# A change to a kernel

A Trainium2 kernel in raw Bass. Each change is traced through the code before it is run; then its result is given, and at the end why.

## The inputs

From the reference program:

~~~python
kernel_name = 'mk_flamingo_gated_d1_seqx_r4_f37d0c'
~~~

The reference program's inputs, by name, type and shape:

~~~text
x: float32 [32, 128, 256]
ctx_1024: float32 [32, 128, 256]
g_xattn: float32 [1]
g_ffn: float32 [1]
L0_xattn_w_q: float32 [256, 256]
L0_xattn_b_q: float32 [256]
L0_xattn_w_k: float32 [256, 256]
L0_xattn_b_k: float32 [256]
L0_xattn_w_v: float32 [256, 256]
L0_xattn_b_v: float32 [256]
L0_xattn_w_o: float32 [256, 256]
L0_xattn_b_o: float32 [256]
L0_ffn_W1: float32 [8, 256, 1024]
L0_ffn_b1: float32 [8, 1024]
L0_ffn_W2: float32 [8, 1024, 256]
L0_ffn_b2: float32 [8, 256]
L0_ffn_Wr: float32 [256, 8]
L0_ffn_br: float32 [8]
~~~

## The kernel

This version passes the check below. Parts that the changes do not touch are left out, as marked.

~~~python
import concourse.bass as bass
from concourse import mybir
from contextlib import ExitStack
F32 = mybir.dt.float32
F32R = mybir.dt.float32r
F16 = mybir.dt.float16
BF16 = mybir.dt.bfloat16
I32 = mybir.dt.int32
ALU = mybir.AluOpType
ACT = mybir.ActivationFunctionType
AX = mybir.AxisListType.X
ADD_ALL = bass.bass_isa.ReduceOp.add
MAX_ALL = bass.bass_isa.ReduceOp.max
P = 128
B, S, D = 32, 128, 256
T = B * S
HEADS, DK = 16, 16
KC = D // P
H = 1024
HC = H // P
E = 8
GT = 2
NG = B // GT
# ... lines 24 to 30 left out
TILE = 2 * P
REG = T + TILE
ROW = D + E + 8
MAIN_TILES = (2 * T + E * (TILE - 1)) // TILE
ALL_TILES = E * T // TILE
# ... lines 36 to 41 stand in the diff
    def __call__(self, ins):
        self.k += 1
        ins.then_inc(self.sem, 1)
        self.eng.wait_ge(self.sem, self.k)
    def later(self, ins):
        self.k += 1
        ins.then_inc(self.sem, 1)
    def wait(self):
        self.eng.wait_ge(self.sem, self.k)
    def restart(self):
        if self.k:
            self.eng.sem_clear(self.sem)
        self.k = 0
def there(g):
    return 0 <= g < NG if isinstance(g, int) else True
def bass_flamingo(nc, x, ctx_in, g_xattn, g_ffn, w_q, b_q, w_k, b_k, w_v, b_v, w_o, b_o,
                  W1, b1, W2, b2, Wr, br, out):
    xs_dram = nc.dram_tensor("token_rows", [E * REG + TILE, ROW], F32, kind="Internal").ap()
    w_dram = nc.dram_tensor("split_weights", [E, 2, P, 2 * 2048], F16, kind="Internal").ap()
    with ExitStack() as stack:
        def sb(name, shape, dt=F32):
            return stack.enter_context(nc.sbuf_tensor(name, shape, dt))
        def sem(name):
            return stack.enter_context(nc.semaphore(name))
        wts = sb("wts", [P, E, 4 * 2048], F16)
# ... lines 67 to 71 left out
        stage = [passing[:, 4096 * i:4096 * (i + 1)].bitcast(F32) for i in range(2)]
        split = [passing[:, 8192 + 4096 * i:8192 + 4096 * (i + 1)].rearrange("p (a n) -> p a n", a=2)
                 for i in range(2)]
        ident = sb("ident", [P, P])
# ... lines 76 to 83 left out
        region0 = sb("region0", [P, 8])
        base = sb("base", [P, 8])
        mostsel = sb("mostsel", [P, GT])
# ... lines 87 to 89 left out
        power = sb("power", [P, GT])
        wscale = sb("wscale", [P, 2, 8])
        wsquares = sb("wsquares", [P, 2, 8])
# ... lines 93 to 98 stand in the diff
        experts(nc, env)
def attention_and_routing(nc, env):
# ... lines 101 to 112 stand in the diff
        def sem(name):
            return stack.enter_context(nc.semaphore(name))
        wq, wk, wv, wo = (sb(f"w{c}_sb", [P, KC, D]) for c in "qkvo")
# ... lines 116 to 141 left out
        ints = sb("ints", [P, 3, 8], I32)
        lg, mx, lgs = sb("lg", [P, GT, E]), sb("mx", [P, GT, 8]), sb("lgs", [P, GT, E])
        msk, msk16 = sb("msk", [P, GT, E]), sb("msk16", [P, GT, E], BF16)
# ... lines 145 to 151 stand in the diff
        SB = [bank[3], bank[4]]
        TB = [bank[5], bank[6]]
        OB = bank[7]
# ... lines 155 to 157 left out
        x_loaded, c_loaded, kst_ready, qst_ready, x2_stored, scattered, w_staged, w_stored = (
# ... lines 159 to 178 left out
        ex_ready, pos_psum, pos_read = sem("ex_ready"), sem("pos_psum"), sem("pos_read")
        slots_ready = sem("slots_ready")
# ... lines 181 to 187 stand in the diff
            order = [(cT_ready, 1, lambda i: i + 1), (xT_ready, 1, lambda i: i + 1),
                     (x2T_ready, -1, lambda i: 2 * i + 1), (aoT_ready, -1, lambda i: 2 * i + 2),
# ... lines 190 to 211 left out
        def arrived(eng, sems, g, par, dmas=1, ok=True):
            if ok:
                eng.wait_ge(sems[par], (g - par) * (8 * dmas) + 16 * dmas)
        def settled(eng):
            eng.sem_inc(waits_taken, 1)
# ... lines 217 to 219 left out
        with nc.Block() as block:
            @block.sync
            def _(sp):
# ... lines 223 to 226 left out
                def it(g, par, half):
# ... lines 228 to 279 left out
                    if there(g - 1):
                        sp.wait_ge(x2_ready, g * GT)
                        settled(sp)
                        sp.dma_start(group_rows(out, g - 1), x2[1 - par][:, :, :]).then_inc(x2_stored[1 - par], 16)
                        sp.wait_ge(w_low, g * 4)
                        settled(sp)
# ... lines 286 to 298 stand in the diff
                    settled(sp)
# ... lines 300 to 306 stand in the diff
                step.later(pool.memset(ident[:, :], 0.0))
                step.later(pool.memset(mask4[:, :, :], 0.0))
                step.later(pool.memset(earlier[:, :], 1.0))
                step.later(pool.memset(padrow[:, :], 0.0))
# ... lines 311 to 313 left out
                pool.iota(padrow[:, D + E:D + E + 1].bitcast(I32), pattern=[[0, 1]], base=T,
                          channel_multiplier=1).then_inc(consts, 1)
                pool.affine_select(out=ident[:, :], in_=ident[:, :], compare_op=ALU.not_equal,
                                   fill=1.0, base=0, pattern=[[-1, P]], channel_multiplier=1).then_inc(consts, 1)
                pool.affine_select(out=mask4[:, :, :], in_=mask4[:, :, :], compare_op=ALU.is_ge,
                                   fill=MASKED, base=0, pattern=[[0, 4], [-1, P]],
                                   channel_multiplier=1).then_inc(consts, 1)
                pool.affine_select(out=earlier[:, :], in_=earlier[:, :], compare_op=ALU.is_gt,
                                   fill=0.0, base=0, pattern=[[1, P]], channel_multiplier=-1).then_inc(consts, 1)
                pool.iota(ints[:, 0, :], pattern=[[1, 8]], base=0, channel_multiplier=0).then_inc(consts, 1)
                pool.iota(ints[:, 1, :], pattern=[[1, 8]], base=1, channel_multiplier=0).then_inc(consts, 1)
                pool.iota(ints[:, 2, :], pattern=[[REG, 8]], base=0, channel_multiplier=0).then_inc(consts, 1)
# ... lines 326 to 331 stand in the diff
                        if n in (1, 5) and there(g - 1):
                            b = n // 4
# ... lines 334 to 336 left out
                        if there(pg):
                            pool.wait_ge(exp_ready, pg * QUADS + q + 1)
                            settled(pool)
                            pool.affine_select(out=probs[q % 4][:, :, :], in_=probs[q % 4][:, :, :],
                                               compare_op=ALU.is_ge, fill=0.0, base=0,
                                               pattern=[[0, 4], [1, P]],
                                               channel_multiplier=-1).then_inc(probs_ready, 1)
                        if n == 5 and there(g + 1):
# ... lines 345 to 347 left out
                            pool.tensor_tensor(xb[1 - par][:, :, :], xin[1 - par][:, :, :],
                                               bo_all[:, :].unsqueeze(1).to_broadcast([P, GT, D]),
                                               ALU.add).then_inc(xb_ready, 1)
                        if n >= 4 and there(g - 2):
# ... lines 352 to 355 left out
                            pool.indirect_dma_start(
# ... lines 357 to 359 left out
                                bounds_check=E * REG - 1, oob_is_err=False).then_inc(scattered[par], 16)
                        if n == 7 and there(g):
# ... lines 362 to 364 left out
                            pool.partition_all_reduce(allsum[:, par, :], partsum[:, :], P, ADD_ALL).then_inc(w_total, 1)
                        if n == 7 and there(g + 2):
                            pool.wait_ge(var1_ready, g + 3)
                            when(pool, there(g + 1), xn_ready, g + 2)
# ... lines 369 to 374 stand in the diff
            def _(act):
                act.wait_ge(params, 16 * 16)
                act.activation(tgx[:, :], gates_in[:, 0:1], ACT.Tanh).then_inc(tanh_ready, 1)
                act.activation(tgf[:, :], gates_in[:, 1:2], ACT.Tanh).then_inc(tanh_ready, 1)
                def first_part(g, g1, par, n):
                    w, dst, ps, psum, done, restacked = (
# ... lines 381 to 387 left out
                    last.then_inc(done, 1)
                def it(g, par, half):
                    g1, p1 = g + 1, 1 - par
                    for n in range(QUADS):
# ... lines 392 to 394 left out
                        if there(pg):
# ... lines 396 to 398 left out
                            act.activation(probs[q % 4][:, :, :].rearrange("p a q -> p (a q)"), TB[q % 2][:, :],
                                           ACT.Exp, scale=float(DK) ** -0.5).then_inc(exp_ready, 1)
# ... lines 401 to 411 left out
                        if n in (2, 4) and there(g1):
                            dst, rest, left, done = ((keys, k_rest, k_left, k_second) if n == 2 else
                                                     (queries, q_rest, q_left, q_second))
                            act.wait_ge(left, g1 + 1)
                            act.activation(dst[:, 1, :, :], rest[:, :, :], ACT.Copy).then_inc(done, 1)
# ... lines 417 to 451 left out
            def _(dve):
# ... lines 453 to 464 left out
                dve.tensor_copy(ident16[:, :], ident[:, :]).then_inc(dve_consts, 1)
                step.wait()
                dve.wait_ge(tanh_ready, 2)
                dve.tensor_scalar(bo_all[:, :], bo_all[:, :], tgx[:, 0:1], None, ALU.mult).then_inc(bias_ready, 1)
                def variance(src, bn_, mv, done):
                    step(dve.bn_stats(bn_, src))
                    step(dve.bn_aggr(mv, bn_))
                    dve.tensor_scalar_add(mv[:, 1:2], mv[:, 1:2], EPS).then_inc(done, 1)
                def rest(g1, n):
                    w, dst, left, psum, first, done = ((1, keys, k_rest, PJB, k_first, k_left) if n == 1 else
# ... lines 475 to 481 left out
                    last.then_inc(done, 1)
                def third(g1, p1, n):
                    dst, left, second, done, restacked = (
# ... lines 485 to 488 left out
                    dve.tensor_tensor(dst[:, 2, :, :], left[:, :, :], dst[:, 1, :, :], ALU.subtract).then_inc(done, 1)
                def normalise(g, b):
# ... lines 491 to 495 left out
                    dve.tensor_tensor(ao[b][:, :, :], o[:, :, 0:DK],
                                      rden[:, :].unsqueeze(2).to_broadcast([P, HEADS, DK]),
                                      ALU.mult).then_inc(ao_ready, 1)
                def residual(g, b, psum, i):
# ... lines 500 to 503 left out
                    dve.scalar_tensor_tensor(out=x2[i][:, b, :], in0=psum[:, 0:D], scalar=tgx[:, 0:1],
                                             in1=xb[i][:, b, :], op0=ALU.mult, op1=ALU.add).then_inc(x2_ready, 1)
                    dve.wait_ge(x2_ready, t + 1)
                    variance(x2[i][:, b, :], bn[:, b, :], mv2[:, b, :], var2_ready)
                def norm2(g, b, i):
                    dve.wait_ge(rstd2_ready, g * GT + b + 1)
                    arrived(dve, scattered, g - 2, i, 4, there(g - 2))
                    dve.tensor_scalar(pay[i][:, b, 0:D], x2[i][:, b, :], mv2[:, b, 0:1], rs2[:, b:b + 1],
                                      ALU.subtract, ALU.mult).then_inc(xn2_ready, 1)
                def over_ranks(a):
                    return a.unsqueeze(2).to_broadcast([P, GT, 8, E])
                def it(g, par, half):
# ... lines 516 to 518 left out
                    for n in range(QUADS):
# ... lines 520 to 523 left out
                        if n == 2 and there(g - 2):
# ... lines 525 to 527 left out
                            dve.tensor_tensor(base[:, :], base[:, :], PJA[:, GT * E:GT * E + E],
                                              ALU.add).then_inc(pos_read, 1)
                        if there(g):
                            dve.wait_ge(s_psum, g * QUADS + n + 1)
                            when(dve, n >= 2 or there(g - 1), st_psum, g * QUADS + n - 1)
                            dve.tensor_reduce(rowmax[n % 2][:, :], SB[n % 2][:, :].rearrange("p (a k) -> p a k", a=4),
                                              AX, ALU.max).then_inc(max_ready, 1)
                        if n == 0 and there(g - 1):
# ... lines 536 to 539 left out
                            dve.tensor_scalar(wnow[:, p1:p1 + 1].bitcast(I32), ebits[:, :], -float(1 << 23),
                                              204.0 * (1 << 23), ALU.mult, ALU.add).then_inc(w_scaled, 1)
# ... lines 542 to 547 left out
                        if n in (2, 4, 5, 6) and there(g - 1):
# ... lines 549 to 551 left out
                            dve.scalar_tensor_tensor(out=split[p1][:, 1, c], in0=stage[p1][:, c],
                                                     scalar=wnow[:, p1:p1 + 1], in1=split[p1][:, 0, c],
                                                     op0=ALU.mult, op1=ALU.subtract).then_inc(w_low, 1)
# ... lines 555 to 565 left out
                        if n == 1 and there(g - 2):
# ... lines 567 to 578 left out
                            if True:
                                numbers = pay[par][:, :, D + E:D + E + 1].bitcast(I32)
                                step.later(dve.tensor_scalar(numbers, numbers, float(2 * GT * P), None, ALU.add))
                            step.later(dve.tensor_tensor(inv[:, :, :], rank0[:, :].unsqueeze(1).to_broadcast([P, GT, 8]),
                                                         cnt[:, :, E - 1:E].to_broadcast([P, GT, 8]), ALU.is_ge))
                            step(dve.tensor_tensor(sel[:, :, :, :], over_ranks(cm[:, :, :]),
# ... lines 585 to 592 stand in the diff
                                                     op1=ALU.add).then_inc(slots_ready, 1)
                            dve.wait_ge(slots_ready, g - 1)
                            step.later(dve.tensor_copy(all_slots[:, bass.ds((g - 2) * GT, GT), :], slots[:, :, :]))
                        if n in (2, 4) and there(g1):
                            third(g1, p1, n)
                        if n == 3 and there(g1):
                            dve.wait_ge(v_psum, g1 + 1)
                            when(dve, there(g - 1), pv_psum, g * QUADS)
                            dve.tensor_tensor(va[p1][:, :, :, 0:DK],
                                              PJB[:, :].rearrange("p (b h v) -> p b h v", b=GT, h=HEADS),
                                              bv_all[:, :].rearrange("p (h v) -> p h v", h=HEADS).unsqueeze(1)
                                              .to_broadcast([P, GT, HEADS, DK]), ALU.add).then_inc(va_ready, 1)
# ... lines 605 to 608 left out
                        if n == 7 and there(g + 2):
# ... lines 610 to 613 left out
                            step.wait()
# ... lines 615 to 617 left out
                            step.wait()
                            dve.tensor_scalar_add(mv1[:, :, 1:2], mv1[:, :, 1:2], EPS).then_inc(var1_ready, 1)
                        if n == 7 and there(g - 1):
                            dve.wait_ge(r_psum, g)
                            dve.tensor_tensor(lg[:, :, :], PJA[:, 0:GT * E].rearrange("p (b e) -> p b e", b=GT),
                                              br_all[:, :].unsqueeze(1).to_broadcast([P, GT, E]),
                                              ALU.add).then_inc(logits_read, 1)
# ... lines 625 to 629 left out
                            step.later(dve.tensor_tensor(msk[:, :, :], lg[:, :, :],
                                                         mx[:, :, 1:2].to_broadcast([P, GT, E]), ALU.is_ge))
                            dve.tensor_tensor(msk16[:, :, :], lg[:, :, :],
                                              mx[:, :, 1:2].to_broadcast([P, GT, E]), ALU.is_ge).then_inc(mask_ready, 1)
                            dve.tensor_tensor(lgs[:, :, :], lg[:, :, :], mx[:, :, 0:1].to_broadcast([P, GT, E]),
# ... lines 635 to 640 stand in the diff
                pe.wait_ge(params, 16 * 16)
                def transposes(parts, done):
                    for i, (src, n) in enumerate(parts):
                        last = pe.transpose(BT[:, i * P:(i + 1) * P], src, ident[:, :])
                    last.then_inc(done, 1)
# ... lines 646 to 649 left out
                def it(g, par, half):
                    g1, p1 = g + 1, 1 - par
                    for n in range(QUADS):
# ... lines 653 to 667 left out
                        if n == 0 and there(g - 1):
                            pe.wait_ge(aoT_ready, (g - 1) * GT + 1)
                            when(pe, there(g - 2), logits_read, g - 1)
                            product(PJA[:, 0:D], lambda k: aoT[0][:, k, :], lambda k: wo[:, k, :]).then_inc(o_psum, 1)
# ... lines 672 to 750 left out
                        if n == 4 and there(g - 1):
# ... lines 752 to 754 left out
                            product(PJB[:, 0:D], lambda k: aoT[1][:, k, :], lambda k: wo[:, k, :]).then_inc(o_psum, 1)
                        if n == 7 and there(g - 1):
# ... lines 757 to 760 left out
                            for b in range(GT):
                                last = product(PJA[:, b * E:(b + 1) * E], lambda k: x2T[:, k, b * P:(b + 1) * P],
# ... lines 763 to 773 stand in the diff
        def sem(name):
            return stack.enter_context(nc.semaphore(name))
        b2_all = sb("b2_all", [P, E, D])
        xs = [sb(f"xs{i}", [P, 2, ROW]) for i in range(4)]
        xh = [sb(f"xh{i}", [P, 2, KC, TILE], F16) for i in range(2)]
        hf = sb("hf", [P, HC, TILE])
# ... lines 780 to 806 stand in the diff
        h_psum, gelu_ready, split_ready = sem("h_psum"), sem("gelu_ready"), sem("split_ready")
        y_psum, yb_ready, yg_ready = sem("y_psum"), sem("yb_ready"), sem("yg_ready")
        dve_steps, pool_steps, waits_taken = sem("dve_steps"), sem("pool_steps"), sem("waits_taken")
        def settled(eng):
            eng.sem_inc(waits_taken, 1)
# ... lines 812 to 832 left out
        def expert_of(eng, i):
            return eng.value_load(tile_expert[0:1, bass.ds(i, 1)], min_val=0, max_val=E - 1)
        def added_value(i):
            return i * 16 + 16
# ... lines 837 to 877 stand in the diff
                        step(pool.tensor_copy(tie_idx[:, :], all_slots[:, bass.ds(t, 1), :].rearrange("p a r -> p (a r)")))
                        pool.indirect_dma_start(out=tie_row[:, :], out_offset=None, in_=xs_dram[:, :],
                                                in_offset=bass.IndirectOffsetOnAxis(ap=tie_idx[:, 0:1], axis=0)
                                                ).then_inc(ties_in, 16)
                        pool.wait_ge(ties_in, t * (16 * 7) + 16)
                        settled(pool)
                        for r in range(2, 8):
                            pool.indirect_dma_start(out=xs_dram[:, :],
                                                    out_offset=bass.IndirectOffsetOnAxis(ap=tie_idx[:, r:r + 1], axis=0),
                                                    in_=tie_row[:, :], in_offset=None, bounds_check=E * REG - 1,
                                                    oob_is_err=False).then_inc(ties_in, 16)
                        pool.wait_ge(ties_in, t * (16 * 7) + 16 * 7)
# ... lines 890 to 895 stand in the diff
                            pool.wait_ge(yg_ready, i * 2 + half + 1)
                            when(pool, half == 1 or before(i, 1), added[1 - half],
                                 added_value(i if half == 1 else i - 1))
                            settled(pool)
                            numbers = xs[m][:, half, D + E:D + E + 1].bitcast(I32)
                            pool.indirect_dma_start(
                                out=out[:, :], out_offset=bass.IndirectOffsetOnAxis(ap=numbers, axis=0),
                                in_=yg[m % 2][:, half, :], in_offset=None, compute_op=ALU.add
                                ).then_inc(added[half], 16)
                def last(tiles):
                    for half in range(2):
                        pool.wait_ge(added[half], added_value(tiles - 1))
                pipeline(pool, it, 0, MAIN_TILES)
                last(MAIN_TILES)
                ties = pool.value_load(mostint[0:1, 0:1], min_val=0, max_val=E)
                with pool.If(ties > 2):
                    pipeline(pool, it, MAIN_TILES, ALL_TILES)
# ... lines 913 to 920 stand in the diff
                        when(act, before(i + 2, 2), h_psum, (i + 1) * 4)
                        act.activation(xh[m % 2][:, 0, :, :], XT[:, :].rearrange("p (k t) -> p k t", k=KC), ACT.Copy,
# ... lines 923 to 933 left out
                    if there(0):
# ... lines 935 to 937 left out
                        for half in range(2):
                            act.activation(yg[m % 2][:, half, :], yb[m % 2][:, half, :], ACT.Copy,
                                           scale=xs[m][:, half, bass.ds(e + D, 1)]).then_inc(yg_ready, 1)
                all_tiles(act, it)
# ... lines 942 to 997 stand in the diff
                        dve.wait_ge(xhi_ready, i + 3)
                        dve.scalar_tensor_tensor(out=xh[m % 2][:, 1, :, :].rearrange("p k t -> p (k t)"),
                                                 in0=XT[:, :], scalar=X_SCALE,
                                                 in1=xh[m % 2][:, 0, :, :].rearrange("p k t -> p (k t)"),
                                                 op0=ALU.mult, op1=ALU.subtract).then_inc(xlo_ready, 1)
                    if there(1):
                        e = expert_of(dve, i + 1)
                        b = (m + 1) % 2
                        for quarter in range(4):
# ... lines 1007 to 1012 left out
                            dve.scalar_tensor_tensor(out=hh[b][:, 1, c, :].rearrange("p c t -> p (c t)"), in0=full,
                                                     scalar=hscale[:, bass.ds(e, 1)], in1=high,
                                                     op0=ALU.mult, op1=ALU.subtract).then_inc(split_ready, 1)
                    if there(0):
# ... lines 1017 to 1019 left out
                        dve.scalar_tensor_tensor(out=yb[m % 2][:, :, :],
# ... lines 1021 to 1023 left out
                                                 op0=ALU.mult, op1=ALU.add).then_inc(yb_ready, 1)
                    settled(dve)
                    step.restart()
                settled(dve)
                step.restart()
# ... lines 1029 to 1036 stand in the diff
                        expert[0] = expert[1] if m > 0 and not isinstance(i, int) else expert_of(pe, i)
                    if there(1):
                        expert[1] = expert_of(pe, i + 1)
                    if there(2):
                        pe.wait_ge(row_in[(m + 2) % 4], row_value(i + 2, (m + 2) % 4))
                        when(pe, before(i + 2, 1), xlo_ready, i + 2)
                        for k in range(KC):
                            for half in range(2):
                                at = k * TILE + half * P
                                last = pe.transpose(XT[:, at:at + P], xs[(m + 2) % 4][:, half, k * P:(k + 1) * P],
                                                    ident[:, :])
                        last.then_inc(xT_psum, 1)
                    if there(1):
# ... lines 1050 to 1055 stand in the diff
                                at = wp * 2048 + k * H + c * P
                                last = pe.matmul(HB[c // 2][:, c % 2 * TILE:(c % 2 + 1) * TILE],
                                                 wts[:, bass.ds(expert[1], 1), at:at + P], xh[b][:, xp, k, :],
# ... lines 1059 to 1107 left out
~~~

## The check

Each version is built for the chip and then run in the instruction-level simulator with its race detector on. The run must end, and the outputs must be finite and agree with the reference within bounds. A version can fail by a data race, a semaphore race, a deadlock, NaN or inf, wrong values, a read of memory that it has not written, or a refusal by the build. The simulator fills memory that was never written with NaN and refuses most reads of bytes that still belong to an earlier tile. The race detector takes semaphore waits and drains, with what follows from them, as order. Queue order serves between TensorE's matmuls and transposes, except in the row-tile case below; on another engine it does not order a compute instruction's write after an earlier compute instruction's read, whatever the distance. It also counts as data races, when nothing orders them, two engines on one PSUM bank and 32-partition quadrant, reads included; two matmuls from different row tiles of one tiling mode into one bank and quadrant; and two Pool instructions in which different Q7 cores both read or both write the same 16 partitions, the cores being counted from each operand's start partition. A wait on an engine's compute instruction covers its earlier compute instructions. Most reads of SBUF or PSUM bytes last written under another tensor's name are refused, padding included.

## Change 1, to the kernel above

~~~diff
--- before.py
+++ after.py
@@ -36,6 +36,9 @@
 EARLY = 4
 X_SCALE = 1024.0
 OFF_BIG = 1.0e6
+def load_weights(sp, wts, w_dram, e, done):
+    for layer in range(2):
+        sp.dma_start(wts[:, e, 4096 * layer:4096 * (layer + 1)], w_dram[e, layer]).then_inc(done, 16)
 class Links:
     def __init__(self, eng, sem):
         self.eng, self.sem, self.k = eng, sem, 0
@@ -93,6 +96,22 @@
         padrow = sb("padrow", [P, ROW])
         all_slots = sb("all_slots", [P, B, 8], I32)
         b1t = sb("b1t", [P, E, HC])
+        gscale, hscale, yscale = sb("gscale", [P, E]), sb("hscale", [P, E]), sb("yscale", [P, E])
+        small = sb("small", [P, 6, E])
+        smallint = sb("smallint", [P, 3, E], I32)
+        b1sq = sb("b1sq", [P, E, HC])
+        pcol, minus_T = sb("pcol", [P, 1]), sb("minus_T", [P, 2, E])
+        padidx = sb("padidx", [P, 2, E], I32)
+        most = sb("most", [P, 2])
+        mostint = sb("mostint", [P, 1], I32)
+        tile_no = sb("tile_no", [1, ALL_TILES])
+        past = sb("past", [1, ALL_TILES, E])
+        te, ts = sb("te", [1, ALL_TILES]), sb("ts", [1, ALL_TILES])
+        tile_no_int = te[:, :].bitcast(I32)
+        tile_expert, tile_row = sb("tile_expert", [1, ALL_TILES], I32), sb("tile_row", [1, ALL_TILES], I32)
+        numbers_made, pad_rows_ready, table_ready = sem("numbers_made"), sem("pad_rows_ready"), sem("table_ready")
+        b1_sums, b1_total, most_ready, most_total = sem("b1_sums"), sem("b1_total"), sem("most_ready"), sem("most_total")
+        scales_ready, weights_in = sem("scales_ready"), sem("weights_in")
         bank = [stack.enter_context(nc.psum_tensor(f"bank{i}", [P, 512], F32)) for i in range(8)]
         env = dict(locals())
         attention_and_routing(nc, env)
@@ -101,12 +120,12 @@
     (x, ctx_in, g_xattn, g_ffn, w_q, b_q, w_k, b_k, w_v, b_v, w_o, b_o, W1, b1, W2, Wr, br, out,
      xs_dram, w_dram, bank, qst, kst, ident, negident, ident16, mask4, earlier, ones16, rank1,
      rank0, ones8, region0, base, mostsel, tgx, tgf, gates_in, power, wscale, wsquares, padrow,
-     b1t, stage, split, all_slots, wts) = (env[k] for k in (
+     b1t, stage, split, all_slots, wts, tile_no_int, numbers_made, weights_in) = (env[k] for k in (
          "x", "ctx_in", "g_xattn", "g_ffn", "w_q", "b_q", "w_k", "b_k", "w_v", "b_v", "w_o", "b_o",
          "W1", "b1", "W2", "Wr", "br", "out", "xs_dram", "w_dram", "bank", "qst", "kst", "ident",
          "negident", "ident16", "mask4", "earlier", "ones16", "rank1", "rank0", "ones8", "region0",
          "base", "mostsel", "tgx", "tgf", "gates_in", "power", "wscale", "wsquares", "padrow",
-         "b1t", "stage", "split", "all_slots", "wts"))
+         "b1t", "stage", "split", "all_slots", "wts", "tile_no_int", "numbers_made", "weights_in"))
     with ExitStack() as stack:
         def sb(name, shape, dt=F32):
             return stack.enter_context(nc.sbuf_tensor(name, shape, dt))
@@ -145,7 +164,7 @@
         ex, em, esum, erec = sb("ex", [P, GT, E]), sb("em", [P, GT, E]), sb("esum", [P, GT]), sb("erec", [P, GT])
         cnt, cm, inv = sb("cnt", [P, GT, E]), sb("cm", [P, GT, E]), sb("inv", [P, GT, E])
         pos, slotf = sb("pos", [P, GT, E]), sb("slotf", [P, GT, E])
-        sel, selpos = sb("sel", [P, GT, 8, E]), sb("selpos", [P, GT, 8, E])
+        sel = sb("sel", [P, GT, 8, E])
         slots = sb("slots", [P, GT, 8], I32)
         BT = bank[0]
         PJA, PJB = bank[1], bank[2]
@@ -181,7 +200,6 @@
         w_sums, w_total, w_scaled = sem("w_sums"), sem("w_total"), sem("w_scaled")
         w_high, w_low = sem("w_high"), sem("w_low")
         mask_ready = sem("mask_ready")
-        early_weights = sem("early_weights")
         dve_consts, waits_taken = sem("dve_consts"), sem("waits_taken")
         dve_steps, pool_steps = sem("dve_steps"), sem("pool_steps")
         def bt_before(g, k):
@@ -286,13 +304,15 @@
                         e = half - (1 - par)
                         rows = w_dram[bass.ds(e, 1), 1 - par, :, :].rearrange("a p n -> p (a n)")
                         sp.dma_start(rows, split[1 - par].rearrange("p a n -> p (a n)")).then_inc(w_stored[1 - par], 16)
-                    if isinstance(g, int) and g == NG - 2:
-                        for i in range(2):
-                            arrived(sp, w_stored, 2 * (EARLY - 1) + i, i)
-                            settled(sp)
-                        for e in range(EARLY):
-                            sp.dma_start(wts[:, e, :].rearrange("p (a n) -> p a n", a=2),
-                                         w_dram[e].rearrange("a p n -> p a n")).then_inc(early_weights, 16)
+                    if isinstance(g, int) and g >= NG - 2:
+                        e = g - (NG - 2)
+                        if e == 0:
+                            for i in range(2):
+                                arrived(sp, w_stored, 2 * (EARLY - 1) + i, i)
+                                settled(sp)
+                        else:
+                            sp.wait_ge(weights_in, 16 * 2 * e)
+                        load_weights(sp, wts, w_dram, e, weights_in)
                 loop_over_groups(sp, it)
                 for i in range(2):
                     arrived(sp, x2_stored, NG - 2 + i, i)
@@ -300,7 +320,6 @@
                     arrived(sp, w_stored, NG - 2 + i, i)
                     settled(sp)
                 sp.wait_ge(params, 16 * 16)
-                sp.wait_ge(early_weights, 16 * EARLY)
             @block.gpsimd
             def _(pool):
                 step = Links(pool, pool_steps)
@@ -326,6 +345,8 @@
                 for i in range(2):
                     pool.iota(pay[i][:, :, D + E:D + E + 1].bitcast(I32), pattern=[[P, GT], [0, 1]],
                               base=(i - 2) * GT * P, channel_multiplier=1).then_inc(consts, 1)
+                pool.iota(tile_no_int, pattern=[[1, ALL_TILES]], base=0, channel_multiplier=0
+                          ).then_inc(numbers_made, 1)
                 def it(g, par, half):
                     for n in range(QUADS):
                         q, pg = (QUADS - 1, g - 1) if n == 0 else (n - 1, g)
@@ -369,6 +390,12 @@
                             pool.tensor_tensor(rs1[:, :], mv1[:, :, 1], power[:, 0:GT],
                                                ALU.pow).then_inc(rstd1_ready, 1)
                 loop_over_groups(pool, it)
+                pool.wait_ge(env["most_ready"], 1)
+                pool.partition_all_reduce(env["most"][:, 1:2], env["most"][:, 0:1], P,
+                                          MAX_ALL).then_inc(env["most_total"], 1)
+                pool.wait_ge(env["b1_sums"], 1)
+                pool.partition_all_reduce(env["small"][:, 1, :], env["small"][:, 0, :], P,
+                                          ADD_ALL).then_inc(env["b1_total"], 1)
                 for i in range(2):
                     arrived(pool, scattered, NG - 2 + i, i, 4)
             @block.scalar
@@ -585,8 +612,8 @@
                                                    rank1[:, :].unsqueeze(1).unsqueeze(3).to_broadcast([P, GT, 8, E]),
                                                    ALU.is_equal))
                         if n == 2 and there(g - 2):
-                            step(dve.tensor_tensor(selpos[:, :, :, :], sel[:, :, :, :], over_ranks(pos[:, :, :]), ALU.mult))
-                            step(dve.tensor_reduce(slotf[:, :, :], selpos[:, :, :, :], AX, ALU.add))
+                            step(dve.tensor_tensor(sel[:, :, :, :], sel[:, :, :, :], over_ranks(pos[:, :, :]), ALU.mult))
+                            step(dve.tensor_reduce(slotf[:, :, :], sel[:, :, :, :], AX, ALU.add))
                             arrived(dve, scattered, g - 3, p1, 4, there(g - 3))
                             dve.scalar_tensor_tensor(out=slots[:, :, :], in0=inv[:, :, :], scalar=OFF_BIG,
                                                      in1=slotf[:, :, :], op0=ALU.mult,
@@ -635,6 +662,8 @@
                                               ALU.subtract).then_inc(shifted_ready, 1)
                             dve.wait_ge(shifted_ready, g)
                 loop_over_groups(dve, it)
+                step.restart()
+                tile_table(dve, step, env)
             @block.tensor
             def _(pe):
                 pe.wait_ge(dve_consts, 1)
@@ -763,11 +792,72 @@
                                                lambda k: wr[:, k, :])
                             last.then_inc(r_psum, 1)
                 loop_over_groups(pe, it)
+def tile_table(dve, step, env):
+    (region0, base, mostsel, wscale, wsquares, padrow, b1t, gscale, hscale, yscale, small, smallint,
+     b1sq, pcol, minus_T, padidx, most, mostint, tile_no_int, tile_no, past, te, ts, tile_expert,
+     tile_row, numbers_made, pad_rows_ready, table_ready, b1_sums, b1_total, most_ready, most_total,
+     scales_ready) = (env[k] for k in (
+         "region0", "base", "mostsel", "wscale", "wsquares", "padrow", "b1t", "gscale", "hscale",
+         "yscale", "small", "smallint", "b1sq", "pcol", "minus_T", "padidx", "most", "mostint",
+         "tile_no_int", "tile_no", "past", "te", "ts", "tile_expert", "tile_row", "numbers_made",
+         "pad_rows_ready", "table_ready", "b1_sums", "b1_total", "most_ready", "most_total",
+         "scales_ready"))
+    dve.tensor_reduce(most[:, 0:1], mostsel[:, :], AX, ALU.max).then_inc(most_ready, 1)
+    step.later(dve.tensor_copy(pcol[:, :], padrow[:, D + E:D + E + 1].bitcast(I32)))
+    step(dve.tensor_tensor(b1sq[:, :, :], b1t[:, :, :], b1t[:, :, :], ALU.mult))
+    dve.tensor_reduce(small[:, 0, :], b1sq[:, :, :], AX, ALU.add).then_inc(b1_sums, 1)
+    for half in range(2):
+        step.later(dve.memset(minus_T[:, half, :], float(half * P - T)))
+    step.wait()
+    for half in range(2):
+        dve.scalar_tensor_tensor(out=padidx[:, half, :], in0=base[:, :], scalar=pcol[:, 0:1],
+                                 in1=minus_T[:, half, :], op0=ALU.add, op1=ALU.add
+                                 ).then_inc(pad_rows_ready, 1)
+    step(dve.tensor_tensor(small[:, 2, :], base[:, :], region0[:, :], ALU.subtract))
+    step(dve.tensor_scalar(smallint[:, 0, :], small[:, 2, :], float(TILE - 1), None, ALU.add))
+    step(dve.tensor_scalar(smallint[:, 1, :], smallint[:, 0, :], TILE.bit_length() - 1, None, ALU.logical_shift_right))
+    step.later(dve.memset(small[:, 4, :], 1.0))
+    step(dve.tensor_copy(small[:, 3, :], smallint[:, 1, :]))
+    step.later(dve.tensor_tensor_scan(small[:, 5, :], small[:, 4, :], small[:, 3, :], 0.0, ALU.mult, ALU.add))
+    dve.wait_ge(numbers_made, 1)
+    step(dve.tensor_copy(tile_no[:, :], tile_no_int))
+    def by_tile(a):
+        return a.unsqueeze(1).to_broadcast([1, ALL_TILES, E])
+    step(dve.tensor_tensor(past[:, :, :], tile_no[:, :].unsqueeze(2).to_broadcast([1, ALL_TILES, E]),
+                           by_tile(small[0:1, 5, :]), ALU.is_ge))
+    step(dve.tensor_reduce(te[:, :], past[:, :, :], AX, ALU.add))
+    step(dve.tensor_tensor(past[:, :, :], past[:, :, :], by_tile(small[0:1, 3, :]), ALU.mult))
+    step.later(dve.tensor_scalar(tile_expert[:, :], te[:, :], float(E - 1), None, ALU.min))
+    step(dve.tensor_reduce(ts[:, :], past[:, :, :], AX, ALU.add))
+    step(dve.tensor_tensor(ts[:, :], tile_no[:, :], ts[:, :], ALU.subtract))
+    step.later(dve.tensor_scalar(te[:, :], te[:, :], float(REG), None, ALU.mult))
+    step(dve.tensor_scalar(ts[:, :], ts[:, :], float(TILE), None, ALU.mult))
+    step(dve.tensor_tensor(ts[:, :], ts[:, :], te[:, :], ALU.add))
+    step(dve.tensor_scalar(tile_row[:, :], ts[:, :], float(E * REG), None, ALU.min))
+    dve.wait_ge(most_total, 1)
+    dve.tensor_copy(mostint[:, :], most[:, 1:2]).then_inc(table_ready, 1)
+    one = float(1 << 23)
+    dve.tensor_scalar(gscale[:, :].bitcast(I32), wscale[:, 0, :].bitcast(I32), -1.0, 244 * one,
+                      ALU.mult, ALU.add)
+    dve.wait_ge(b1_total, 1)
+    step(dve.scalar_tensor_tensor(out=small[:, 0, :], in0=wsquares[:, 0, :], scalar=256.0,
+                                  in1=small[:, 1, :], op0=ALU.mult, op1=ALU.add))
+    step(dve.tensor_scalar(small[:, 0, :], small[:, 0, :], 2.0, None, ALU.mult))
+    step(dve.tensor_scalar(smallint[:, 0, :], small[:, 0, :].bitcast(I32), 24, None, ALU.logical_shift_right))
+    step(dve.tensor_scalar(hscale[:, :].bitcast(I32), smallint[:, 0, :], -one, 204 * one,
+                           ALU.mult, ALU.add))
+    step.later(dve.tensor_scalar(small[:, 0, :].bitcast(I32), hscale[:, :].bitcast(I32), -1.0, 254 * one,
+                                 ALU.mult, ALU.add))
+    step(dve.tensor_scalar(small[:, 1, :].bitcast(I32), wscale[:, 1, :].bitcast(I32), -1.0, 254 * one,
+                           ALU.mult, ALU.add))
+    dve.tensor_tensor(yscale[:, :], small[:, 0, :], small[:, 1, :], ALU.mult).then_inc(scales_ready, 1)
 def experts(nc, env):
     (out, b2, xs_dram, w_dram, bank, wts, ident, region0, base, mostsel, wscale, wsquares, padrow,
-     b1t, all_slots) = (env[k] for k in (
-         "out", "b2", "xs_dram", "w_dram", "bank", "wts", "ident", "region0", "base", "mostsel",
-         "wscale", "wsquares", "padrow", "b1t", "all_slots"))
+     b1t, all_slots, gscale, hscale, yscale, padidx, mostint, tile_expert, tile_row, weights_in) = (
+         env[k] for k in (
+             "out", "b2", "xs_dram", "w_dram", "bank", "wts", "ident", "region0", "base", "mostsel",
+             "wscale", "wsquares", "padrow", "b1t", "all_slots", "gscale", "hscale", "yscale", "padidx",
+             "mostint", "tile_expert", "tile_row", "weights_in"))
     with ExitStack() as stack:
         def sb(name, shape, dt=F32):
             return stack.enter_context(nc.sbuf_tensor(name, shape, dt))
@@ -780,27 +870,13 @@
         hh = [sb(f"hh{i}", [P, 2, HC, TILE], F16) for i in range(2)]
         yb = [sb(f"yb{i}", [P, 2, D]) for i in range(2)]
         yg = [sb(f"yg{i}", [P, 2, D]) for i in range(2)]
-        gscale, hscale, yscale = sb("gscale", [P, E]), sb("hscale", [P, E]), sb("yscale", [P, E])
-        small = sb("small", [P, 6, E])
-        smallint = sb("smallint", [P, 3, E], I32)
-        b1sq = sb("b1sq", [P, E, HC])
-        pcol, minus_T = sb("pcol", [P, 1]), sb("minus_T", [P, 2, E])
-        padidx = sb("padidx", [P, 2, E], I32)
-        most = sb("most", [P, 2])
-        mostint = sb("mostint", [P, 1], I32)
-        tile_no_int, tile_no = sb("tile_no_int", [1, ALL_TILES], I32), sb("tile_no", [1, ALL_TILES])
-        past, pastn = sb("past", [1, ALL_TILES, E]), sb("pastn", [1, ALL_TILES, E])
-        te, ts = sb("te", [1, ALL_TILES]), sb("ts", [1, ALL_TILES])
-        tile_expert, tile_row = sb("tile_expert", [1, ALL_TILES], I32), sb("tile_row", [1, ALL_TILES], I32)
         tie_idx = sb("tie_idx", [P, 8], I32)
         tie_row = sb("tie_row", [P, ROW])
         XT = bank[0]
         HB = bank[1:5]
         YB = [bank[5], bank[6]]
-        weights_in, b2_in, pads_in, ties_in = sem("weights_in"), sem("b2_in"), sem("pads_in"), sem("ties_in")
-        numbers_made, pad_rows_ready, table_ready = sem("numbers_made"), sem("pad_rows_ready"), sem("table_ready")
-        b1_sums, b1_total, most_ready, most_total = sem("b1_sums"), sem("b1_total"), sem("most_ready"), sem("most_total")
-        scales_ready, rows_placed = sem("scales_ready"), sem("rows_placed")
+        b2_in, pads_in, ties_in = sem("b2_in"), sem("pads_in"), sem("ties_in")
+        rows_placed = sem("rows_placed")
         row_in = [sem(f"row_in{i}") for i in range(4)]
         added = [sem(f"added{i}") for i in range(2)]
         xT_psum, xhi_ready, xlo_ready = sem("xT_psum"), sem("xhi_ready"), sem("xlo_ready")
@@ -837,41 +913,38 @@
         with nc.Block() as block:
             @block.sync
             def _(sp):
-                for e in range(EARLY, E):
-                    sp.dma_start(wts[:, e, :].rearrange("p (a n) -> p a n", a=2),
-                                 w_dram[e].rearrange("a p n -> p a n")).then_inc(weights_in, 16)
                 sp.dma_start(b2_all[:, :, :].rearrange("p e d -> p (e d)"), b2.partition_broadcast(P)).then_inc(b2_in, 16)
                 sp.wait_ge(rows_placed, 1)
-                sp.wait_ge(table_ready, 1)
                 def it(i, m, there):
                     if there(2):
                         j = i + 2
                         when(sp, before(j, 4), added[1], added_value(i - 2))
                         settled(sp)
                         row = sp.value_load(tile_row[0:1, bass.ds(j, 1)], min_val=0, max_val=E * REG)
+                        sp.wait_ge(pads_in, expert_of(sp, j) * (16 * 2) + 16 * 2)
+                        settled(sp)
                         sp.dma_start(xs[(m + 2) % 4][:, :, :],
                                      xs_dram[bass.ds(row, TILE), :].rearrange("(h p) r -> p h r", h=2)
                                      ).then_inc(row_in[(m + 2) % 4], 16)
+                    if isinstance(i, int) and -1 <= i <= 1:
+                        for e in {-1: (EARLY,), 0: (EARLY + 1,), 1: range(EARLY + 2, E)}[i]:
+                            sp.wait_ge(weights_in, 16 * 2 * e)
+                            load_weights(sp, wts, w_dram, e, weights_in)
                 all_tiles(sp, it)
-                sp.wait_ge(weights_in, 16 * (E - EARLY))
+                sp.wait_ge(weights_in, 16 * 2 * E)
                 sp.wait_ge(b2_in, 16)
             @block.gpsimd
             def _(pool):
                 step = Links(pool, pool_steps)
-                pool.iota(tile_no_int[:, :], pattern=[[1, ALL_TILES]], base=0, channel_multiplier=0).then_inc(numbers_made, 1)
-                pool.wait_ge(most_ready, 1)
-                pool.partition_all_reduce(most[:, 1:2], most[:, 0:1], P, MAX_ALL).then_inc(most_total, 1)
-                pool.wait_ge(b1_sums, 1)
-                pool.partition_all_reduce(small[:, 1, :], small[:, 0, :], P, ADD_ALL).then_inc(b1_total, 1)
-                pool.wait_ge(pad_rows_ready, 2)
-                for e in range(E):
+                def padding(e):
+                    if e > 0:
+                        pool.wait_ge(pads_in, 16 * 2 * e)
                     for half in range(2):
                         pool.indirect_dma_start(
                             out=xs_dram[:, :],
                             out_offset=bass.IndirectOffsetOnAxis(ap=padidx[:, half, e:e + 1], axis=0),
                             in_=padrow[:, :], in_offset=None).then_inc(pads_in, 16)
-                pool.wait_ge(pads_in, 16 * 2 * E)
-                pool.wait_ge(table_ready, 1)
+                padding(0)
                 ties = pool.value_load(mostint[0:1, 0:1], min_val=0, max_val=E)
                 with pool.If(ties > 2):
                     with pool.Fori(0, B) as t:
@@ -890,6 +963,9 @@
                         settled(pool)
                         step.restart()
                 pool.sem_inc(rows_placed, 1)
+                for e in range(1, E):
+                    padding(e)
+                pool.wait_ge(pads_in, 16 * 2 * E)
                 def it(i, m, there):
                     if there(0):
                         for half in range(2):
@@ -913,8 +989,6 @@
                     last(ALL_TILES)
             @block.scalar
             def _(act):
-                act.wait_ge(scales_ready, 1)
-                act.wait_ge(table_ready, 1)
                 def it(i, m, there):
                     if there(2):
                         act.wait_ge(xT_psum, i + 3)
@@ -942,56 +1016,6 @@
             @block.vector
             def _(dve):
                 step = Links(dve, dve_steps)
-                dve.tensor_reduce(most[:, 0:1], mostsel[:, :], AX, ALU.max).then_inc(most_ready, 1)
-                step.later(dve.tensor_copy(pcol[:, :], padrow[:, D + E:D + E + 1].bitcast(I32)))
-                step(dve.tensor_tensor(b1sq[:, :, :], b1t[:, :, :], b1t[:, :, :], ALU.mult))
-                dve.tensor_reduce(small[:, 0, :], b1sq[:, :, :], AX, ALU.add).then_inc(b1_sums, 1)
-                for half in range(2):
-                    step.later(dve.memset(minus_T[:, half, :], float(half * P - T)))
-                step.wait()
-                for half in range(2):
-                    dve.scalar_tensor_tensor(out=padidx[:, half, :], in0=base[:, :], scalar=pcol[:, 0:1],
-                                             in1=minus_T[:, half, :], op0=ALU.add, op1=ALU.add
-                                             ).then_inc(pad_rows_ready, 1)
-                step(dve.tensor_tensor(small[:, 2, :], base[:, :], region0[:, :], ALU.subtract))
-                step(dve.tensor_scalar(smallint[:, 0, :], small[:, 2, :], float(TILE - 1), None, ALU.add))
-                step(dve.tensor_scalar(smallint[:, 1, :], smallint[:, 0, :], TILE.bit_length() - 1, None, ALU.logical_shift_right))
-                step.later(dve.memset(small[:, 4, :], 1.0))
-                step(dve.tensor_copy(small[:, 3, :], smallint[:, 1, :]))
-                step.later(dve.tensor_tensor_scan(small[:, 5, :], small[:, 4, :], small[:, 3, :], 0.0, ALU.mult, ALU.add))
-                dve.wait_ge(numbers_made, 1)
-                step(dve.tensor_copy(tile_no[:, :], tile_no_int[:, :]))
-                def by_tile(a):
-                    return a.unsqueeze(1).to_broadcast([1, ALL_TILES, E])
-                step(dve.tensor_tensor(past[:, :, :], tile_no[:, :].unsqueeze(2).to_broadcast([1, ALL_TILES, E]),
-                                       by_tile(small[0:1, 5, :]), ALU.is_ge))
-                step.later(dve.tensor_tensor(pastn[:, :, :], past[:, :, :], by_tile(small[0:1, 3, :]), ALU.mult))
-                step(dve.tensor_reduce(te[:, :], past[:, :, :], AX, ALU.add))
-                step.later(dve.tensor_scalar(tile_expert[:, :], te[:, :], float(E - 1), None, ALU.min))
-                step(dve.tensor_reduce(ts[:, :], pastn[:, :, :], AX, ALU.add))
-                step(dve.tensor_tensor(ts[:, :], tile_no[:, :], ts[:, :], ALU.subtract))
-                step.later(dve.tensor_scalar(te[:, :], te[:, :], float(REG), None, ALU.mult))
-                step(dve.tensor_scalar(ts[:, :], ts[:, :], float(TILE), None, ALU.mult))
-                step(dve.tensor_tensor(ts[:, :], ts[:, :], te[:, :], ALU.add))
-                step(dve.tensor_scalar(tile_row[:, :], ts[:, :], float(E * REG), None, ALU.min))
-                dve.wait_ge(most_total, 1)
-                dve.tensor_copy(mostint[:, :], most[:, 1:2]).then_inc(table_ready, 1)
-                one = float(1 << 23)
-                dve.tensor_scalar(gscale[:, :].bitcast(I32), wscale[:, 0, :].bitcast(I32), -1.0, 244 * one,
-                                  ALU.mult, ALU.add)
-                dve.wait_ge(b1_total, 1)
-                step(dve.scalar_tensor_tensor(out=small[:, 0, :], in0=wsquares[:, 0, :], scalar=256.0,
-                                              in1=small[:, 1, :], op0=ALU.mult, op1=ALU.add))
-                step(dve.tensor_scalar(small[:, 0, :], small[:, 0, :], 2.0, None, ALU.mult))
-                step(dve.tensor_scalar(smallint[:, 0, :], small[:, 0, :].bitcast(I32), 24, None, ALU.logical_shift_right))
-                step(dve.tensor_scalar(hscale[:, :].bitcast(I32), smallint[:, 0, :], -one, 204 * one,
-                                       ALU.mult, ALU.add))
-                step.later(dve.tensor_scalar(small[:, 0, :].bitcast(I32), hscale[:, :].bitcast(I32), -1.0, 254 * one,
-                                             ALU.mult, ALU.add))
-                step(dve.tensor_scalar(small[:, 1, :].bitcast(I32), wscale[:, 1, :].bitcast(I32), -1.0, 254 * one,
-                                       ALU.mult, ALU.add))
-                dve.tensor_tensor(yscale[:, :], small[:, 0, :], small[:, 1, :], ALU.mult).then_inc(scales_ready, 1)
-                dve.wait_ge(scales_ready, 1)
                 dve.wait_ge(b2_in, 16)
                 def it(i, m, there):
                     if there(2):
@@ -1029,8 +1053,6 @@
                 all_tiles(dve, it)
             @block.tensor
             def _(pe):
-                pe.wait_ge(weights_in, 16 * (E - EARLY))
-                pe.wait_ge(table_ready, 1)
                 expert = {}
                 def it(i, m, there):
                     if there(0):
@@ -1050,6 +1072,8 @@
                         b = (m + 1) % 2
                         terms = [(wp, xp, k) for wp, xp in ((0, 0), (0, 1), (1, 0)) for k in range(KC)]
                         pe.wait_ge(xlo_ready, i + 2)
+                        pe.wait_ge(weights_in, expert[1] * (16 * 2) + 16 * 2)
+                        settled(pe)
                         for c in range(HC):
                             when(pe, c % 2 == 0 and before(i + 1, 1), gelu_ready, i * 4 + c // 2 + 1)
                             for q, (wp, xp, k) in enumerate(terms):
~~~

### Trace

1. Hunks in order.
 - `load_weights`: two DMAs per expert into `wts[:, e]`, +32 on `done`.
 - Outer scope takes over the small tables, their semaphores and `weights_in`. `tile_no_int` becomes a view of `te`.
 - `env` tuples are extended.
 - `selpos` goes; the product is written into `sel`.
 - `early_weights` goes.
 - SP loads expert `g - 14` per trip from g = 14; its final wait on early weights goes.
 - Pool: `iota` into `te`, and two all-reduces after the loop.
 - DVE: after the loop, `step.restart()` and `tile_table`, where `pastn` becomes in-place `past`.
 - Experts: SP waits on `pads_in` per tile and loads experts 4..7 at i = -1, 0, 1. Pool pads expert 0 first and the others after `rows_placed`. ACT, DVE and PE lose their table waits. PE waits on `weights_in` per expert.

2. Outer allocation. Growth is about 7.5 KB per partition: `past` 4096, `tile_no`, `te`, `ts`, `tile_expert` and `tile_row` 512 each, and the rest under 1 KB. `selpos` gives back 512. The attention total cannot be formed from the printed lines.

3. Does `tile_no_int` as a view of `te` break the name rule or the order? Pool writes it with `numbers_made`; DVE runs `dve.wait_ge(numbers_made, 1)`, then `step(dve.tensor_copy(tile_no...))`. The first overwrite, `tensor_reduce(te...)`, comes after that step's wait. Both go under the tensor `te`. Closed.

4. `sel` in place: same shape and same element order on both sides, and each `step` waits before the next instruction. The next trip's write of `sel` follows completed reads. Closed.

5. Weight loads in attention. With NG = 16, g = 14 gives e = 0 and waits for stores 6 and 7, which cover w_dram[0..3]. The trips g = 15, 16, 17 give e = 1, 2, 3 and wait for 32, 64, 96. That the loop ends at g = 17 follows from `there(g - 2)` having to reach group 15. Each pair is issued only when the earlier pairs are complete, so no intermediate count is ambiguous. The two halves of `wts[:, e]` are disjoint. This satisfies the Trainium skill's warning in its DMA page that two DMAs in flight on one semaphore may fill each other's count: the waits are at the full sum.

6. Weight loads in experts. i = -1 waits 128 and loads 4; i = 0 waits 160 and loads 5; i = 1 waits 192 and 224 and loads 6 and 7. The final wait is 256. PE waits 32e + 32, so expert 7 needs 256. Stores of w_dram[4..7] were awaited by SP at the end of attention. Whether trips 0 and 1 have integer `i` lies in `all_tiles`, which is left out.

7. Padding. `padding(0)` puts 32 on `pads_in`; `padding(e)` waits 32e, then adds 32. SP waits 32e + 32 for the tile's expert. Can Pool be held behind SP? All padding precedes Pool's first `yg_ready` wait, and before it Pool waits only on its own DMAs and its own `tensor_copy`. Padding rows start at `base`, past the placed rows, so the tie scatter and another expert's tile do not meet them. No cycle.

8. `tile_table` arithmetic. Old: `pastn = past * counts`, `te = sum(past)`. New: `te` is summed first, waited for, then `past` is multiplied in place and summed into `ts`. `tile_expert` reads `te` under `later`, and the `te *= REG` write follows two `step` waits that cover it. Values are unchanged.

9. Pool's reductions wait on `most_ready` and `b1_sums`, and DVE waits on `most_total` and `b1_total`. DVE gives `most_ready` without needing Pool's later work. No cycle. ACT's removed `scales_ready` wait rests on the boundary between the two blocks.

10. `step.restart()` after `loop_over_groups(dve, it)`. It emits `self.eng.sem_clear(self.sem)` and sets k = 0. Is any increment of `dve_steps` still outstanding there? Take a middle trip, g = 8. At n = 2 the last tracked instruction is `step.later(dve.tensor_copy(all_slots...))`. At n = 7, `step.wait()` under `there(g + 2)` covers it, and the trip ends on `dve.wait_ge(shifted_ready, g)`, a wait on a later DVE instruction that covers all earlier ones. A clear after that trip would be ordered.

11. Trip g = 16: `there(15)` holds, so the n = 7 block runs and ends with the wait for `shifted_ready` 16. Trip g = 17: `there(15)` holds for g - 2, so the n = 1 and n = 2 routing blocks run for group 15. After `slots_ready` is awaited at 16, the copy to `all_slots` is issued with `later`, which increments but does not wait. Next, `n in (2, 4) and there(g1)` needs there(18): false. n = 3: false. n = 7 with `there(g + 2)`: false. n = 7 with `there(g - 1)`, there(16): false. No printed line waits on that copy in the rest of the last trip. Lines 520-523, 542-547, 555-565 and 605-608 are left out; every printed condition around them is false at 17 for n above 2.

12. So the new `sem_clear` follows an outstanding increment. The Trainium skill's PSUM page says sequencer-only instructions, semaphore operations among them, wait for earlier instructions to be dispatched, not completed. The copy's increment may land before or after the clear. If it lands after, the first `step(b1sq...)` in `tile_table` has its wait counted by an increment of the old round, and each later count is one ahead. Previously nothing followed the final `later` in that block, so the open increment was harmless.

13. Could `most_ready` or another wait order it? `restart` comes before the first instruction of `tile_table`, and `Links.restart` has no wait of its own. Nothing printed closes it.

14. Weighing. Values, weight counts and padding counts trace through. The unclosed place is the clear of `dve_steps` after the last trip, with the `all_slots` copy's increment unawaited. It is met on every schedule as an unordered increment and clear, ahead of any damage from early waits. The hidden lines of the trip could hold a covering wait, which leaves room for a pass. The forecast is a semaphore race.

Verdict before the run: it fails with a semaphore race (chance of passing: 37 in 100).

### Result

The version failed with a semaphore race.

~~~text
SemaphoreRace: DVE (I-2446) clears semaphore 181:dve_steps from 15 to 0 but is not ordered after these increments of it, which may then land after it:
  DVE (I-2445) (incremented it to 15)
~~~

## Trying a fix

Steps 10 to 12 found this: the clear of `dve_steps` from 15 to 0 (I-2446) is the added `step.restart()`, and the increment to 15 (I-2445) is likely the last `all_slots` copy, issued with `step.later`. A `step.wait()` before the clear must cover that increment.

~~~diff
--- before.py
+++ after.py
@@ -663,4 +663,5 @@
                             dve.wait_ge(shifted_ready, g)
                 loop_over_groups(dve, it)
+                step.wait()
                 step.restart()
                 tile_table(dve, step, env)
~~~

The added wait asks for the full count `step.k`, 15 by the message, so the increment to 15 comes before the clear and a wait orders both. No other engine is printed as waiting on `dve_steps`, and no space is used. If `k` were 0 the wait would pass at once. The remaining risk is a second fault behind this one: the dropped table waits, the `pads_in` and `weights_in` counts, the `scales_ready` output read in the next block, or the end of `tile_table`. Chance of passing: 72 in 100.

The patched version passed the check.

The pass confirms that the last open increment of `dve_steps` was all that made this race, and that no second fault showed under the check; the patched version was not run on a chip. The patch cures the fault: `step.wait()` asks for the full count before the clear. It gives up only the overlap between that last instruction and the start of `tile_table`. That I-2445 is the `all_slots` copy rests partly on left-out lines.

## Why change 1 failed

The deciding rule comes from the message: a clear must be ordered after each earlier increment of its semaphore. `restart` emits only `self.eng.sem_clear(self.sem)` and has no wait of its own. In the starting kernel no DVE instruction followed the loop in that block, so the open increment met neither a clear nor a later count.

A chip could be harmed: as step 12 says, the increment may land after the clear. Then waits run one ahead: `b1sq`'s wait for 2 can pass on the stray increment plus that of `pcol`, before `b1sq` itself is complete. The skill's page on VectorE measures unfenced same-engine reads as stale. This was not run.

The trace in hindsight. The forecast was right, by the real cause. Step 11 decided it, and steps 10 and 12 give the contrast with a middle trip and the missing order of the clear.

Steps 6, 9 and 11 rested partly on unseen lines: `all_tiles`, the boundary between the blocks, and the hidden lines of the trip. The result settles the last doubt: no hidden line covered the increment to 15. The patched version keeps the weight, padding and table edits, so under this check the other two doubts close as well. The 15 cannot be recounted, since the trip's other tracked instructions are partly left out.

To carry over. When code is appended after a loop and clears the loop's step semaphore, trace the last trip with its edge conditions: an increment issued without a wait may still be open there, although every middle trip ends on a covering wait.
